# A change to a kernel

A Trainium2 kernel in raw Bass. Each change is traced through the code before it is run; then its result is given, and at the end why.

## The inputs

From the reference program:

~~~python
kernel_name = 'mk_flamingo_gated_d1_seqx_r4_48e99e'
~~~

The reference program's inputs, by name, type and shape:

~~~text
x: float32 [4, 1024, 256]
ctx_1024: float32 [4, 77, 256]
_lenS2: int32 [4]
g_xattn: float32 [1]
g_ffn: float32 [1]
L0_xattn_W: float32 [256, 256]
L0_xattn_b: float32 [256]
L0_ffn_router_w: float32 [8, 256]
L0_ffn_w_gate: float32 [8, 512, 256]
L0_ffn_w_up: float32 [8, 512, 256]
L0_ffn_w_down: float32 [8, 256, 512]
~~~

## The kernel

This version passes the check below. Parts that the changes do not touch are left out, as marked.

~~~python
import concourse.bass as bass
from concourse import mybir
from contextlib import ExitStack
F32 = mybir.dt.float32
F32R = mybir.dt.float32r
F16 = mybir.dt.float16
BF16 = mybir.dt.bfloat16
I32 = mybir.dt.int32
U32 = mybir.dt.uint32
ALU = mybir.AluOpType
ACT = mybir.ActivationFunctionType
AX = mybir.AxisListType
P = 128
BATCH, SEQ, D = 4, 1024, 256
CTX = 77
NE, HID, TOPK = 8, 512, 2
N = BATCH * SEQ
DC, HC = D // P, HID // P
G = 4
GROUPS = N // (G * P)
NT = N // P
QT = SEQ // P
KR = 96
OW = D + NE
EPS = 1e-5
MASKED = -float(2 ** 100)
TILES = (TOPK * N - NE) // P + NE
TW = TILES + 1
UNITS = TOPK * NT
CU = TOPK * G
ROW = D + NE
CW = D
XR = 8
AHEAD = 6
TURNS = (TILES - 2) // XR
HALF_CODE = N // 2
DOWN = 2 * HID
HALVES, HW = DC, DOWN + HC // DC * D
CUTS = 4
PIECE = HALVES * HW // CUTS
EARLY, LATE = 3, 3
XS = 5
RANKS = G * NE
COUNTS, LIST = 2 * RANKS, P
def moe_flamingo(nc, x, xT, ctx_rows, ctxT, lens, g_x, g_f, w_rows, wT, b_row, b_col, router, weights, out):
    xn_rows = nc.dram_tensor("xn_rows", (N + P, ROW), F32, kind="Internal").ap()
    es = ExitStack()
    with es:
        def sb(name, shape, dt=F32, stack=es):
            return stack.enter_context(nc.sbuf_tensor(name, shape, dt))
        def pb(name, shape, stack):
            return stack.enter_context(nc.psum_tensor(name, shape, F32))
        def sem(name):
            return es.enter_context(nc.semaphore(name))
        ident = sb("ident", [P, P])
        gates = sb("gates", [P, 2])
        tile_expert = sb("tile_expert", [1, TILES], I32)
        skewed = sb("skewed", [1, 1], I32)
        tiles_used = sb("tiles_used", [1, 1], I32)
        pad_tile = sb("pad_tile", [P, ROW])
        idx = sb("idx", [P, TILES], I32)
        lo = ExitStack()
        raw = [sb(f"raw{h}", [P, NE, HW], F32, lo) for h in range(HALVES)]
        lo.close()
        first_half = ExitStack()
        sb("raw0_before", [P, (NE - LATE) * HW], F32, first_half)
        qrow = sb("qrow", [1, N], BF16, first_half)
        qpos = sb("qpos", [1, SEQ], F16, first_half)
        krow = sb("krow", [1, BATCH * KR], BF16, first_half)
        squares = sb("squares", [P, G, D], F32, first_half)
        brow = sb("brow", [1, OW], F32, first_half)
        first_half.close()
        second_half = ExitStack()
        sb("raw1_before", [P, (2 * NE - LATE) * HW], F32, second_half)
        xTg = sb("xTg", [P, 2, DC, G * P], F32, second_half)
        ex = sb("ex", [P, 2, G, CTX], F32, second_half)
        exn = sb("exn", [P, 2, G, CTX], F32, second_half)
        ctxT_sb = sb("ctxT_sb", [P, DC, BATCH * CTX], F32, second_half)
        wT_sb = sb("wT_sb", [P, DC, OW], F32, second_half)
        second_half.close()
        w_low = [sb(f"w_low{h}", [P, NE * HW], F32R) for h in range(HALVES)]
        li = ExitStack()
        sb("first_experts", [P, EARLY * HW], F32, li)
        at_low = sb("at_low", [P, UNITS, P], F16, li)
        at_tile = sb("at_tile", [P, UNITS, TW], F16, li)
        li.close()
        w_high0 = sb("w_high0", [P, NE * HW], F32R)
        a = ExitStack()
        kr = sb("kr", [KR, BATCH, D], F32, a)
        w_sb = sb("w_sb", [P, DC, D], F32, a)
        xg = sb("xg", [P, XS * G, D], F32, a)
        pay = sb("pay", [P, 2, G, ROW], F32, a)
        vw = sb("vw", [CTX, BATCH, OW], F32, a)
        krT = sb("krT", [P, BATCH, DC, KR], F32, a)
        bcol = sb("bcol", [P, DC], F32, a)
        ones_row = sb("ones_row", [1, CTX], F32, a)
        kst = sb("kst", [KR, BATCH, 6], F32, a)
        kmv = sb("kmv", [KR, BATCH, 2], F32, a)
        lens_i = sb("lens_i", [1, BATCH], I32, a)
        lens_f = sb("lens_f", [1, BATCH], F32, a)
        graw = sb("graw", [P, 2], F32, a)
        kpos = sb("kpos", [1, CTX], F32, a)
        tri = sb("tri", [P, P], BF16, a)
        ones = sb("ones", [P, P], BF16, a)
        iota_e = sb("iota_e", [P, NE], F32, a)
        iota_p = sb("iota_p", [P, P], F16, a)
        iota_t = sb("iota_t", [P, TW], F16, a)
        code = sb("code", [P, NT], F32, a)
        pad_row = sb("pad_row", [P, 1], F32, a)
        negmean = sb("negmean", [P, 2, G], F32, a)
        ssq = sb("ssq", [P, 2, G], F32, a)
        mv = sb("mv", [P, G, 2], F32, a)
        mx = sb("mx", [P, 2, G], F32, a)
        ve = sb("ve", [P, 2, 2 * G], F32, a)
        lnv = sb("lnv", [P, 2 * G], F32, a)
        rt0 = sb("rt0", [P, 2 * G], F32, a)
        rt0v = sb("rt0v", [P, 2 * G], F32, a)
        rt0c = sb("rt0c", [P, 2 * G], F32, a)
        rt = sb("rt", [P, 2, 2 * G], F32, a)
        nb = sb("nb", [P, 2, G], F32, a)
        sr = sb("sr", [P, 2, G, NE], F32, a)
        rs = sb("rs", [P, 2, G], F32, a)
        rg = sb("rg", [P, 2, G], F32, a)
        eT = sb("eT", [CTX, G * P], F32, a)
        lg1 = sb("lg1", [P, G, NE], F32, a)
        lg = sb("lg", [P, G, NE], F32, a)
        st2 = sb("st2", [P, G, 6], F32, a)
        rstd2 = sb("rstd2", [P, 2, G], F32, a)
        nmr2 = sb("nmr2", [P, 2, G], F32, a)
        m8 = sb("m8", [P, G, NE], F32, a)
        mi = sb("mi", [P, G, NE], U32, a)
        oh = sb("oh", [P, GROUPS, TOPK, G, NE], F32, a)
        picks = sb("picks", [P, GROUPS, G, NE], BF16, a)
        pairs = sb("pairs", [P, 2, NE], F32, a)
        npicks = sb("npicks", [P, NE], F32, a)
        carry = sb("carry", [P, GROUPS + 1, NE], BF16, a)
        dl = sb("dl", [P, G], F32, a)
        ed = sb("ed", [P, 2, G], F32, a)
        ed1 = sb("ed1", [P, G], F32, a)
        rw = sb("rw", [P, G], F32, a)
        wk = sb("wk", [P, TOPK, G], F32, a)
        cw = sb("cw", [P, TOPK, G, NE], F32, a)
        po = sb("po", [P, TOPK, G, NE], F32, a)
        rank = sb("rank", [P, UNITS], I32, a)
        low_i = sb("low_i", [P, CU], I32, a)
        low = sb("low", [P, UNITS], F32, a)
        high = sb("high", [P, UNITS], I32, a)
        starts = sb("starts", [P, UNITS, NE], F32, a)
        first = sb("first", [P, UNITS], F32, a)
        col = sb("col", [P, UNITS], F32, a)
        sign = sb("sign", [P, TILES], F32, a)
        size = sb("size", [P, TILES], F32, a)
        none = sb("none", [P, TILES], F32, a)
        shift = sb("shift", [P, TILES], F32, a)
        need = sb("need", [1, NE], F32, a)
        skew_f = sb("skew_f", [1, 1], F32, a)
        soon = sb("soon", [1, NE], F32, a)
        J = sb("J", [1, TILES], F32, a)
        nti = sb("nti", [P, NE], I32, a)
        nts = sb("nts", [P, NE], I32, a)
        ntf = sb("ntf", [P, NE], F32, a)
        cum = sb("cum", [P, NE], F32, a)
        start = sb("start", [P, NE], F32, a)
        one8 = sb("one8", [P, NE], F32, a)
        past = sb("past", [1, TILES, NE], F32, a)
        tex = sb("tex", [1, TILES], F32, a)
        S = pb("S", [P, 2, 512], a)
        ET = pb("ET", [P, 512], a)
        L = pb("L", [P, 512], a)
        O = pb("O", [P, G, 512], a)
# ... lines 171 to 177 left out
        XT = pb("XT", [P, 2, 512], es)
        GT = pb("GT", [P, 512], es)
        UP = pb("UP", [P, 512], es)
        HT = pb("HT", [P, 512], es)
        Y = pb("Y", [P, 2, 512], es)
# ... lines 183 to 201 left out
        dve_steps = sem("dve_steps")
# ... lines 203 to 227 left out
        low_ready = sem("low_ready")
        counts_ready = sem("counts_ready")
        tile_hot = sem("tile_hot")
        list_ready = sem("list_ready")
        idx_ready = sem("idx_ready")
        tables_ready = sem("tables_ready")
# ... lines 234 to 257 left out
        KEYS, GATES, VALUES = 16 * 2, 16 * 2, 16 * 5
        def slot_of(g):
            return g % XS * G
        def rows(g, t):
            return xg[:, slot_of(g) + t]
        def last_tiles(eng, tile):
            used = eng.value_load(tiles_used[:], min_val=TOPK * N // P, max_val=TILES)
            def rest(j):
                if j < TILES:
                    with eng.If(used > j):
                        tile(j)
                        rest(j + 1)
            rest(TURNS * XR)
            return used
        block = es.enter_context(nc.Block())
        @block.sync
        def _(sp):
# ... lines 275 to 278 left out
            def load_x(g):
                sp.dma_start(xg[:, slot_of(g):slot_of(g) + G], x_v[:, g * G:(g + 1) * G, :]
                             ).then_inc(x_loaded[g % 3], 16)
            def load_xT(g):
                sp.dma_start(xTg[:, g % 2], xT_v[:, :, g * G * P:(g + 1) * G * P]).then_inc(xT_loaded[g % 2], 16)
            def load_weights(e, done):
                for h in range(HALVES):
                    sp.dma_start(raw[h][:, e, :], weights[e, :, h]).then_inc(done, 16)
            def store_xn(g):
                sp.wait_ge(rows_ready, g + 1)
                sp.dma_start(xn_v[:, g * G:(g + 1) * G, :], pay[:, g % 2]).then_inc(xn_stored[g % 2], 16)
# ... lines 290 to 318 left out
            load_weights(EARLY + 1, raw_late)
            sp.wait_ge(tables_ready, 1)
            is_skewed = sp.value_load(skewed[:], min_val=0, max_val=1)
            with sp.If(is_skewed == 1):
# ... lines 323 to 331 left out
            for s in range(XR):
                sp.wait_ge(tile_loaded[s], 16 * ((TILES - 1 - s) // XR + 1))
            used = sp.value_load(tiles_used[:], min_val=TOPK * N // P, max_val=TILES)
            sp.wait_ge(y_added, 16 * used + Y_ADDED0)
            sp.sem_inc(passed_sp)
        @block.gpsimd
        def _(pool):
            gp = nc.gpsimd
            exact = dict(allow_small_or_imprecise_dtypes=True)
            gp.memset(ident[:], 1.0)
            gp.memset(krT[:, :, :, CTX + NE:KR], 1.0)
            gp.memset(krow[:], 0.0)
            gp.memset(one8[:], 1.0).then_inc(pool_consts, 1)
            pool.wait_ge(pool_consts, 1)
            gp.affine_select(out=ident[:], in_=ident[:], pattern=[[-1, P]], compare_op=ALU.is_equal,
                             fill=0.0, base=0, channel_multiplier=1).then_inc(pool_consts, 1)
            gp.iota(kpos[:], [[1, CTX]], base=0, channel_multiplier=0, **exact)
            gp.iota(qpos[:], [[1, SEQ]], base=0, channel_multiplier=0, **exact)
            pool.wait_ge(lens_loaded, 16)
            gp.tensor_copy(lens_f[:], lens_i[:]).then_inc(pool_consts, 1)
            pool.wait_ge(pool_consts, 3)
            for b in range(BATCH):
                gp.tensor_scalar(krow[:, b * KR:b * KR + CTX], kpos[:], lens_f[:, b:b + 1], MASKED,
                                 ALU.is_ge, ALU.mult)
            for b in range(BATCH):
                gp.tensor_scalar(qrow[:, b * SEQ:(b + 1) * SEQ], qpos[:], lens_f[:, b:b + 1], None, ALU.is_ge
                                 ).then_inc(masks_ready, 1)
            gp.memset(tri[:], 1.0)
            gp.memset(ones[:], 1.0)
            gp.memset(carry[:, 0], 0.0)
            gp.memset(pad_tile[:], 0.0).then_inc(pool_consts, 1)
            pool.wait_ge(pool_consts, 4)
            gp.affine_select(out=tri[:], in_=tri[:], pattern=[[1, P]], compare_op=ALU.is_gt,
                             fill=0.0, base=0, channel_multiplier=-1)
            gp.iota(code[:, 0:NT // 2], [[P, NT // 2]], base=1, channel_multiplier=1, **exact)
            gp.iota(code[:, NT // 2:NT], [[-P, NT // 2]], base=-1, channel_multiplier=-1, **exact)
            gp.iota(pad_row[:], [[1, 1]], base=N + 1, channel_multiplier=1, **exact)
            gp.iota(iota_e[:], [[1, NE]], base=0, channel_multiplier=0, **exact)
            gp.iota(iota_p[:], [[1, P]], base=0, channel_multiplier=0, **exact)
            gp.iota(iota_t[:], [[1, TW]], base=0, channel_multiplier=0, **exact)
            gp.iota(J[:], [[1, TILES]], base=0, channel_multiplier=0, **exact)
            gp.iota(need[:], [[CUTS, NE]], base=2, channel_multiplier=0, **exact).then_inc(pool_consts, 1)
            gp.dma_start(xn_rows[N:N + P, :], pad_tile[:]).then_inc(pads_stored, 16)
            gp.dma_start(out[N:N + P, :], pad_tile[:, 0:D]).then_inc(y_added, Y_ADDED0)
            pool.wait_ge(gates_ready, 1)
            done = [0]
            def step(ins):
                done[0] += 1
                ins.then_inc(pool_steps, 1)
                pool.wait_ge(pool_steps, done[0])
            def scaled_exp(g):
                q = g % 2
                pool.wait_ge(exp_ready, g + 1)
                pool.wait_ge(recip_ready, g + 1)
                if g >= 2:
                    pool.wait_ge(expT_ready, g - 1)
                for t in range(G):
                    last = gp.tensor_scalar(exn[:, q, t], ex[:, q, t], rg[:, q, t:t + 1], gates[:, 0:1],
                                            ALU.mult, ALU.mult)
                last.then_inc(exn_ready, 1)
            def normed_rows(k):
                q = k % 2
                pool.wait_ge(bias2_ready, k + 1)
                if k >= 2:
                    pool.wait_ge(xn_stored[q], 16 * (k // 2))
                for t in range(G):
                    gp.tensor_scalar(pay[:, q, t, 0:D], rows(k, t), rstd2[:, q, t:t + 1], nmr2[:, q, t:t + 1],
                                     ALU.mult, ALU.add)
            def routed(k):
                q = k % 2
                pool.wait_ge(chosen, k + 1)
                gp.tensor_tensor(picks[:, k], oh[:, k, 0], oh[:, k, 1], ALU.add).then_inc(picks_ready, 1)
                pool.wait_ge(gap_exp_ready, k + 1)
                gp.tensor_scalar(ed1[:], ed[:, q], 1.0, None, ALU.add).then_inc(gap_sum_ready, 1)
                pool.wait_ge(picks_ready, k + 1)
                step(gp.tensor_tensor(pairs[:], picks[:, k, 0:2], picks[:, k, 2:4], ALU.add))
                step(gp.tensor_tensor(npicks[:], pairs[:, 0], pairs[:, 1], ALU.add))
                if k > 0:
                    pool.wait_ge(carry_ready, k)
                gp.tensor_tensor(carry[:, k + 1], carry[:, k], npicks[:], ALU.add).then_inc(carry_ready, 1)
            def weighed(k):
                q = k % 2
                both = [P, TOPK, G, NE]
                pool.wait_ge(share_ready, k + 1)
                step(gp.tensor_scalar(wk[:, 0], rw[:], gates[:, 1:2], None, ALU.mult))
                step(gp.tensor_tensor(wk[:, 1], wk[:, 0], ed[:, q], ALU.mult))
                step(gp.tensor_tensor(cw[:], oh[:, k], wk[:].unsqueeze(3).to_broadcast(both), ALU.mult))
                gp.tensor_tensor(pay[:, q, :, CW:ROW], cw[:, 0], cw[:, 1], ALU.add).then_inc(rows_ready, 1)
            scaled_exp(0)
            scaled_exp(1)
# ... lines 422 to 427 left out
            def gather(j):
                if j >= XR:
                    pool.wait_ge(y_ready, j - XR + 1)
                gp.indirect_dma_start(out=xt[:, j % XR, :], out_offset=None, in_=xn_rows,
                                      in_offset=bass.IndirectOffsetOnAxis(ap=idx[:, j:j + 1], axis=0)
                                      ).then_inc(tile_loaded[j % XR], 16)
            def add(j):
                pool.wait_ge(y_ready, j + 1)
                pool.wait_ge(y_added, 16 * j + Y_ADDED0)
                gp.indirect_dma_start(out=out, out_offset=bass.IndirectOffsetOnAxis(ap=idx[:, j:j + 1], axis=0),
                                      in_=y[:, j % 2, :], in_offset=None, compute_op=ALU.add).then_inc(y_added, 16)
            pool.wait_ge(pads_stored, 16)
            for r in range(2):
                pool.wait_ge(xn_stored[r], 16 * GROUPS // 2)
                pool.wait_ge(x2_stored[r], 16 * GROUPS // 2)
            pool.wait_ge(y_added, Y_ADDED0)
            pool.wait_ge(idx_ready, 1)
            for j in range(AHEAD):
                gather(j)
# ... lines 447 to 452 left out
        def _(act):
            def load(dst, src, done):
                act.dma_start(dst, src).then_inc(done, 16)
# ... lines 456 to 474 left out
            def sum_squares(g):
                act.wait_ge(x_loaded[g % 3], 16 * (g // 3 + 1))
                act.wait_ge(negmean_ready, g + 1)
                for t in range(G):
                    last = nc.scalar.activation(squares[:, t], rows(g, t), ACT.Square, bias=negmean[:, g % 2, t:t + 1],
                                                accum_out=ssq[:, g % 2, t:t + 1])
                last.then_inc(ssq_ready, 1)
            def inverse_sqrt(n):
                act.wait_ge(var_ready, n + 1)
                nc.scalar.activation(lnv[:], ve[:, n % 2], ACT.Ln).then_inc(ln_ready, 1)
                act.wait_ge(ln_ready, n + 1)
                nc.scalar.activation(rt0[:], lnv[:], ACT.Exp, scale=-0.5).then_inc(rsqrt_ready, 1)
            def exponentials(g):
                q = g % 2
                act.wait_ge(negmax_ready, g + 1)
                for t in range(G):
                    last = nc.scalar.activation(ex[:, q, t], S[:, q, t * KR:t * KR + CTX], ACT.Exp,
                                                bias=nb[:, q, t:t + 1], scale=rt[:, q, t:t + 1],
                                                accum_out=rs[:, q, t:t + 1])
                last.then_inc(exp_ready, 1)
            def copy_expT(g):
                act.wait_ge(expT_ready, g + 1)
                nc.scalar.copy(eT[:], ET[0:CTX, :]).then_inc(expT_copied, 1)
            def exp_gap(k):
                act.wait_ge(gap_ready, k + 1)
                nc.scalar.activation(ed[:, k % 2], dl[:], ACT.Exp, scale=float(D) ** 0.5).then_inc(gap_exp_ready, 1)
            sum_squares(0)
            inverse_sqrt(0)
# ... lines 503 to 511 left out
            for k in range(GROUPS):
# ... lines 513 to 518 left out
                if k + 2 < GROUPS:
                    copy_expT(k + 2)
            def cut_high(e, h, at, size):
                return nc.scalar.copy(w_high[h][:, bass.ds(e * HW + at, size)],
                                      raw[h][:, bass.ds(e, 1), at:at + size].rearrange("p e n -> p (e n)"))
            def cut_all_high(e):
                for h in range(HALVES):
                    last = cut_high(e, h, 0, HW)
                last.then_inc(weight_high, 1)
# ... lines 528 to 530 left out
            def tile_highs(j, s):
                act.wait_ge(tileT_ready, j + 1)
                nc.scalar.copy(xtT[:, s % 2, 0], XT[:, s % 2, 0:D]).then_inc(tile_high, 1)
            def silu(j, s):
                act.wait_ge(gate_ready, j + 1)
                nc.scalar.activation(hid[:], GT[:], ACT.Silu).then_inc(silu_ready, 1)
            def hidden_highs(j):
                act.wait_ge(hiddenT_ready, j + 1)
                nc.scalar.copy(hT[:, 0], HT[:]).then_inc(hidden_high, 1)
            def weigh(j, s, e):
                act.wait_ge(down_ready, j + 1)
                act.wait_ge(y_added, 16 * (j - 1) + Y_ADDED0)
                nc.scalar.mul(y[:, s % 2], Y[:, s % 2, 0:D], xt[:, s, bass.ds(e + CW, 1)]).then_inc(y_ready, 1)
            act.wait_ge(tables_ready, 1)
            is_skewed = act.value_load(skewed[:], min_val=0, max_val=1)
            with act.If(is_skewed == 1):
                act.wait_ge(raw_late, 16 * HALVES * (NE - EARLY) + RAW_LATE0)
                act.wait_ge(idx_ready, 1)
                for r in range(2):
                    act.wait_ge(xn_stored[r], 16 * GROUPS // 2)
# ... lines 551 to 555 left out
            silu(0, 0)
            def turn(j, s, after=2, piece_of=None):
                hidden_highs(j)
                e = act.value_load(tile_expert[0:1, bass.ds(j, 1)], min_val=0, max_val=NE - 1)
                if after > 0:
                    silu(j + 1, s + 1)
                if after > 1:
                    tile_highs(j + 2, s + 2)
                if piece_of is not None:
                    with act.If(is_skewed == 0):
                        at = s % CUTS * PIECE
                        cut_high(piece_of, at // HW, at % HW, PIECE).then_inc(weight_high, 1)
                weigh(j, s, e)
# ... lines 569 to 581 left out
        def _(dve):
# ... lines 583 to 585 left out
            def per_expert(a):
                return a.unsqueeze(2).to_broadcast([P, G, NE])
# ... lines 588 to 600 left out
            for b in range(BATCH):
                ts(kr[:, b], kr[:, b], kmv[:, b, 0:1], None, ALU.subtract).then_inc(keys_centred, 1)
            dve.wait_ge(pool_consts, 5)
            steps = [0]
            def mark(ins):
                steps[0] += 1
                ins.then_inc(dve_steps, 1)
                return steps[0]
            def after(step):
                dve.wait_ge(dve_steps, step)
            def by_tile(g):
                return S[:, g % 2, 0:G * KR].rearrange("p (t k) -> p t k", t=G)
            def negated_means(g):
                dve.wait_ge(scores_ready, g + 1)
                ts(negmean[:, g % 2], by_tile(g)[:, :, CTX + NE], -1.0 / D, None, ALU.mult).then_inc(negmean_ready, 1)
            def maxima(g):
                return mark(v.tensor_reduce(mx[:, g % 2], by_tile(g)[:, :, 0:CTX], axis=AX.X, op=ALU.max))
            def router_part(g):
                v.tensor_copy(sr[:, g % 2], by_tile(g)[:, :, CTX:CTX + NE])
            def first_variances(g):
                dve.wait_ge(ssq_ready, g + 1)
                return ts(ve[:, g % 2, 0:G], ssq[:, g % 2], float(D) * EPS, None, ALU.add)
            def refine(n):
                q = n % 2
                dve.wait_ge(rsqrt_ready, n + 1)
                after(mark(stt(out=rt0v[:], in0=rt0[:], scalar=-0.5, in1=ve[:, q], op0=ALU.mult, op1=ALU.mult)))
                after(mark(tt(out=rt0c[:], in0=rt0v[:], in1=rt0[:], op=ALU.mult)))
                after(mark(stt(out=rt[:, q], in0=rt0c[:], scalar=1.5, in1=rt0[:], op0=ALU.add, op1=ALU.mult)))
            def negated_maxima(g):
                q = g % 2
                stt(out=nb[:, q], in0=mx[:, q], scalar=-1.0, in1=rt[:, q, 0:G],
                    op0=ALU.mult, op1=ALU.mult).then_inc(negmax_ready, 1)
            def reciprocal_sums(g):
                dve.wait_ge(exp_ready, g + 1)
                v.reciprocal(rg[:, g % 2], rs[:, g % 2]).then_inc(recip_ready, 1)
            def share(k):
                dve.wait_ge(gap_sum_ready, k + 1)
                v.reciprocal(rw[:], ed1[:]).then_inc(share_ready, 1)
            def own_ranks(k):
                dve.wait_ge(ranks_ready, k + 1)
                at = k % 2 * RANKS
                ranks = L[:, at:at + RANKS].rearrange("p (t e) -> p t e", t=G)
                return mark(tt(out=po[:], in0=oh[:, k], in1=ranks.unsqueeze(1).to_broadcast(both), op=ALU.mult))
            def unit_ranks(k, own):
                after(own)
                with nc.allow_low_precision(reason="whole numbers below 2**24, summed in float32"):
                    return mark(v.tensor_reduce(rank[:, k * CU:(k + 1) * CU].rearrange("p (c t) -> p c t", c=TOPK),
                                                po[:], axis=AX.X, op=ALU.add))
            def low_bits(k, ranked):
                after(ranked)
                return mark(v.tensor_single_scalar(low_i[:], rank[:, k * CU:(k + 1) * CU], P - 1, ALU.bitwise_and))
            def low_places(k, masked):
                after(masked)
                return mark(v.tensor_copy(low[:, k * CU:(k + 1) * CU], low_i[:]))
            def at_lows(k):
                for u in range(CU):
                    n = k * G + u % G
                    last = ts(at_low[:, k * CU + u], iota_p[:], low[:, k * CU + u:k * CU + u + 1], code[:, n:n + 1],
                              ALU.is_equal, ALU.mult)
                last.then_inc(low_ready, 1)
            negated_means(0)
            router_part(0)
            maxima(0)
            first_variances(0).then_inc(var_ready, 1)
            negated_means(1)
            router_part(1)
            refine(0)
            negated_maxima(0)
            reduced = maxima(1)
            first_variances(1).then_inc(var_ready, 1)
            reciprocal_sums(0)
            refine(1)
            after(reduced)
            negated_maxima(1)
            reciprocal_sums(1)
            for k in range(GROUPS):
                q, n = k % 2, k + 2
                more = n < GROUPS
# ... lines 679 to 681 left out
                for t in range(0, G, 2):
                    pair = xg[:, at + t:at + t + 2]
                    added.append(mark(tt(out=pair, in0=O[:, t:t + 2, 0:D], in1=pair, op=ALU.add)))
                tt(out=lg1[:], in0=O[:, :, D:OW], in1=sr[:, q], op=ALU.add).then_inc(attn_used, 1)
                if more:
                    negated_means(n)
# ... lines 688 to 701 left out
                after(moments)
                ts(ve[:, q, G:2 * G], mv[:, :, 1], EPS, float(D), ALU.add, ALU.mult).then_inc(var_ready, 1)
                if more:
                    router_part(n)
# ... lines 706 to 712 left out
                logits = mark(tt(out=lg[:], in0=lg1[:], in1=per_expert(rt[:, q, G:2 * G]), op=ALU.mult))
                root = mark(ts(rstd2[:, q], rt[:, q, G:2 * G], float(D) ** 0.5, None, ALU.mult))
                after(logits)
                for t in range(G):
                    last = v.max(m8[:, t], lg[:, t])
                largest = mark(last)
                after(root)
                stt(out=nmr2[:, q], in0=mv[:, :, 0], scalar=-1.0, in1=rstd2[:, q],
                    op0=ALU.mult, op1=ALU.mult).then_inc(bias2_ready, 1)
                after(largest)
                tt(out=dl[:], in0=m8[:, :, 1], in1=m8[:, :, 0], op=ALU.subtract).then_inc(gap_ready, 1)
                for t in range(G):
                    last = v.max_index(mi[:, t], m8[:, t], lg[:, t])
# ... lines 726 to 728 left out
                after(found)
                tt(out=oh[:, k], in0=iota_e[:].unsqueeze(1).unsqueeze(1).to_broadcast(both),
                   in1=mi[:, :, 0:TOPK].rearrange("p t e -> p e t").unsqueeze(3).to_broadcast(both),
                   op=ALU.is_equal).then_inc(chosen, 1)
                if k > 0:
                    ranked = unit_ranks(k - 1, own)
# ... lines 735 to 743 left out
            ranked = unit_ranks(last_group, own_ranks(last_group))
            placed = low_places(last_group, low_bits(last_group, ranked))
            high_bits = mark(v.tensor_single_scalar(high[:], rank[:], P.bit_length() - 1, ALU.logical_shift_right))
            dve.wait_ge(counts_ready, 1)
            counted = mark(ts(nti[:], L[:, COUNTS:COUNTS + NE], float(P - 1), None, ALU.add))
            after(placed)
            at_lows(last_group)
            after(counted)
            after(mark(v.tensor_single_scalar(nts[:], nti[:], P.bit_length() - 1, ALU.logical_shift_right)))
            after(mark(v.tensor_copy(ntf[:], nts[:])))
            after(mark(v.tensor_tensor_scan(cum[:], one8[:], ntf[:], 0.0, ALU.mult, ALU.add)))
            begun = mark(tt(out=start[:], in0=cum[:], in1=ntf[:], op=ALU.subtract))
            after(begun)
            after(mark(tt(out=starts[:], in0=oh[:].rearrange("p g c t e -> p (g c t) e"),
                          in1=start[:].unsqueeze(1).to_broadcast([P, UNITS, NE]), op=ALU.mult)))
            after(mark(v.tensor_reduce(first[:], starts[:], axis=AX.X, op=ALU.add)))
            after(high_bits)
            after(mark(tt(out=col[:], in0=first[:], in1=high[:], op=ALU.add)))
            for u in range(UNITS):
                last = ts(at_tile[:, u], iota_t[:], col[:, u:u + 1], None, ALU.is_equal)
                if u % CU == CU - 1:
                    last.then_inc(tile_hot, 1)
            passed = mark(tt(out=past[:], in0=J[:].unsqueeze(2).to_broadcast([1, TILES, NE]),
                             in1=cum[0:1, :].unsqueeze(1).to_broadcast([1, TILES, NE]), op=ALU.is_ge))
            early = mark(tt(out=soon[:], in0=start[0:1, :], in1=need[:], op=ALU.is_lt))
            after(passed)
            owner = mark(v.tensor_reduce(tex[:], past[:], axis=AX.X, op=ALU.add))
            after(early)
            any_early = mark(v.tensor_reduce(skew_f[:], soon[0:1, 1:NE], axis=AX.X, op=ALU.max))
            v.tensor_copy(tiles_used[:], cum[0:1, NE - 1:NE])
            after(owner)
            ts(tile_expert[:], tex[:], float(NE - 1), None, ALU.min)
            after(any_early)
            v.tensor_copy(skewed[:], skew_f[:]).then_inc(tables_ready, 1)
            dve.wait_ge(list_ready, 1)
            listed = L[:, LIST:LIST + TILES]
            upper = mark(ts(sign[:], listed, 0.0, -2.0, ALU.is_lt, ALU.mult))
            empty = mark(ts(none[:], listed, 0.0, pad_row[:], ALU.is_equal, ALU.mult))
            after(upper)
            sized = mark(stt(out=size[:], in0=sign[:], scalar=1.0, in1=listed, op0=ALU.add, op1=ALU.mult))
            after(empty)
            shifted = mark(stt(out=shift[:], in0=sign[:], scalar=-float(N // 4), in1=none[:], op0=ALU.mult, op1=ALU.add))
            after(sized)
            after(shifted)
            stt(out=idx[:], in0=size[:], scalar=-1.0, in1=shift[:], op0=ALU.add, op1=ALU.add).then_inc(idx_ready, 1)
            def cut_low(e, h, at, size):
                return tt(out=w_low[h][:, bass.ds(e * HW + at, size)],
                          in0=raw[h][:, bass.ds(e, 1), at:at + size].rearrange("p e n -> p (e n)"),
                          in1=w_high[h][:, bass.ds(e * HW + at, size)].bitcast(F32), op=ALU.subtract)
            def cut_all_low(e):
                dve.wait_ge(weight_high, e + 1)
                for h in range(HALVES):
                    cut_low(e, h, 0, HW)
            cut_all_low(0)
            def tile_lows(j, s):
                dve.wait_ge(tile_high, j + 1)
                tt(out=xtT[:, s % 2, 1], in0=XT[:, s % 2, 0:D], in1=xtT[:, s % 2, 0].bitcast(F32),
                   op=ALU.subtract).then_inc(tile_low, 1)
            def gate_up(j, s):
                dve.wait_ge(up_ready, j + 1)
                tt(out=hid[:], in0=hid[:], in1=UP[:], op=ALU.mult).then_inc(hidden_ready, 1)
            def hidden_lows(j):
                dve.wait_ge(hidden_high, j + 1)
                tt(out=hT[:, 1], in0=HT[:], in1=hT[:, 0].bitcast(F32), op=ALU.subtract).then_inc(hidden_low, 1)
            is_skewed = dve.value_load(skewed[:], min_val=0, max_val=1)
            with dve.If(is_skewed == 1):
                for e in range(1, NE):
                    cut_all_low(e)
            tile_lows(0, 0)
            tile_lows(1, 1)
            dve.wait_ge(silu_ready, 1)
            gate_up(0, 0)
            def turn(j, s, after=2, piece_of=None):
                hidden_lows(j)
                if after > 1:
                    tile_lows(j + 2, s + 2)
                if after == 1:
                    dve.wait_ge(silu_ready, j + 2)
                if after > 0:
                    gate_up(j + 1, s + 1)
                if piece_of is not None:
                    with dve.If(is_skewed == 0):
                        dve.wait_ge(weight_high, j + 2)
# ... lines 827 to 831 left out
            for s in range(XR):
                turn(XR * (NE // 2 - 1) + s, s, piece_of=NE - 1 if s < CUTS else None)
            with dve.Fori(NE // 2, TURNS) as i:
                for s in range(XR):
                    turn(XR * i + s, s)
            last_tiles(dve, lambda j: turn(j, j % XR, TILES - 1 - j))
        @block.tensor
        def _(pe):
            mm = nc.tensor.matmul
            pe.wait_ge(pool_consts, 2)
            for b, bank in enumerate((S[:, 0], S[:, 1], ET, O[:, 0])):
                pe.wait_ge(keys_centred, b + 1)
                for c in range(DC):
                    last = nc.tensor.transpose(bank[:, c * KR:(c + 1) * KR], kr[:, b, c * P:(c + 1) * P],
                                               ident[0:KR, 0:KR])
                last.then_inc(krT_ready, 1)
            pe.wait_ge(krT_copied, BATCH)
            def scores(g):
                q, b = g % 2, g * G // QT
                pe.wait_ge(masks_ready, b + 1)
                pe.wait_ge(xT_loaded[q], 16 * (g // 2 + 1))
                if g >= 2:
                    pe.wait_ge(exp_ready, g - 1)
                for t in range(G):
                    bank = S[:, q, t * KR:(t + 1) * KR]
# ... lines 857 to 861 left out
            scores(0)
            pe.wait_ge(values_loaded, VALUES)
            pe.wait_ge(setup_steps, 1)
            routerT = krT[:, 0, :, CTX:CTX + NE]
            for dc in range(DC):
# ... lines 867 to 872 left out
            scores(1)
            pe.wait_ge(wr_copied, 1)
            for b in range(BATCH):
                for c in range(DC):
                    mm(O[0:CTX, b, 0:OW], ctxT_sb[:, c, b * CTX:(b + 1) * CTX], wT_sb[:, c],
                       start=(c == 0), stop=False)
                mm(O[0:CTX, b, 0:OW], ones_row[:], brow[:], start=False, stop=True).then_inc(vw_ready, 1)
            def transpose_exp(g):
                pe.wait_ge(exn_ready, g + 1)
                for t in range(G):
                    last = nc.tensor.transpose(ET[0:CTX, t * P:(t + 1) * P], exn[:, g % 2, t], ident[:])
                last.then_inc(expT_ready, 1)
            def attention(g):
                b = g * G // QT
                pe.wait_ge(expT_copied, g + 1)
                for t in range(G):
                    last = mm(O[:, t, 0:OW], eT[:, t * P:(t + 1) * P], vw[:, b, :], start=True, stop=True)
                last.then_inc(attn_ready, 1)
            def ranks(k):
                pe.wait_ge(picks_ready, k + 1)
                at = k % 2 * RANKS
                to = L[:, at:at + RANKS].rearrange("p (t e) -> p t e", t=G)
                mm(to, ones[:], carry[:, k].unsqueeze(1).to_broadcast([P, G, NE]), start=True, stop=False)
                for t in range(G - 1):
                    mm(to[:, t + 1:G], ones[:], picks[:, k, t:t + 1].to_broadcast([P, G - 1 - t, NE]),
                       start=False, stop=False, skip_group_check=True)
                mm(to, tri[:], picks[:, k], start=False, stop=True).then_inc(ranks_ready, 1)
            transpose_exp(0)
            pe.wait_ge(vw_copied, BATCH)
            attention(0)
            transpose_exp(1)
            scores(2)
            for k in range(GROUPS):
                if k + 1 < GROUPS:
                    pe.wait_ge(attn_used, k + 1)
                    attention(k + 1)
                if k > 0:
                    ranks(k - 1)
                if k + 3 < GROUPS:
                    scores(k + 3)
                if k + 2 < GROUPS:
                    transpose_exp(k + 2)
            pe.wait_ge(carry_ready, GROUPS)
            mm(L[:, COUNTS:COUNTS + NE], ones[:], carry[:, GROUPS], start=True, stop=True).then_inc(counts_ready, 1)
            ranks(GROUPS - 1)
            pe.wait_ge(low_ready, GROUPS)
            for k in range(GROUPS):
                pe.wait_ge(tile_hot, k + 1)
                for u in range(k * CU, (k + 1) * CU):
                    last = mm(L[:, LIST:LIST + TW], at_low[:, u], at_tile[:, u], start=(u == 0), stop=(u == UNITS - 1))
            last.then_inc(list_ready, 1)
            def expert(j):
                return pe.value_load(tile_expert[0:1, bass.ds(j, 1)], min_val=0, max_val=NE - 1)
            def transpose_tile(s):
                for c in range(DC):
                    last = nc.tensor.transpose(XT[:, s % 2, c * P:(c + 1) * P], xt[:, s % XR, c * P:(c + 1) * P], ident[:])
                last.then_inc(tileT_ready, 1)
            parts = (w_high, w_low)
            HI_LO = ((0, 0), (0, 1), (1, 0))
            def first_layer(bank, s, e, k):
                for c in range(DC):
                    for n, (px, pw) in enumerate(HI_LO):
                        last = mm(bank[:], xtT[:, s % 2, px, c * P:(c + 1) * P],
                                  parts[pw][c][:, bass.ds(e * HW + k * HID, HID)],
                                  start=(c == 0 and n == 0), stop=(c == DC - 1 and n == 2))
                return last
            def gate(j, s, e):
                pe.wait_ge(tile_low, j + 1)
                first_layer(GT, s, e, 0).then_inc(gate_ready, 1)
            def up(j, s, e):
                first_layer(UP, s, e, 1).then_inc(up_ready, 1)
            def transpose_hidden(j, s):
                pe.wait_ge(hidden_ready, j + 1)
                for c in range(HC):
                    last = nc.tensor.transpose(HT[:, c * P:(c + 1) * P], hid[:, c * P:(c + 1) * P], ident[:])
                last.then_inc(hiddenT_ready, 1)
            def down(j, s, e):
                pe.wait_ge(hidden_low, j + 1)
                for px in range(2):
                    for c in range(HC):
                        for pw in range(2 - px):
                            last = mm(Y[:, s % 2, 0:D], hT[:, px, c * P:(c + 1) * P],
                                      parts[pw][c // (HC // DC)][:, bass.ds(e * HW + DOWN + c % (HC // DC) * D, D)],
                                      start=(px == 0 and c == 0 and pw == 0), stop=(px == 1 and c == HC - 1))
                last.then_inc(down_ready, 1)
            def turn(j, s, turns, e=None, e1=None, after=2):
                e2 = None
                transpose_hidden(j, s)
                if after > 0:
                    if e1 is None:
                        e1 = expert(j + 1)
                    gate(j + 1, s + 1, e1)
                if after > 1:
                    pe.wait_ge(tile_loaded[(s + 2) % XR], 16 * (turns + 1 + (s + 2) // XR))
                    transpose_tile(s + 2)
                if after > 0:
# ... lines 969 to 974 left out
                return e1, e2
            pe.wait_ge(tables_ready, 1)
            e = expert(0)
            for j in range(2):
                pe.wait_ge(tile_loaded[j], 16)
                transpose_tile(j)
            gate(0, 0, e)
# ... lines 982 to 987 left out
            def tile(j):
                known[:] = turn(j, j % XR, TURNS, *known, TILES - 1 - j)
            last_tiles(pe, tile)
def kernel(x, ctx_1024, _lenS2, g_xattn, g_ffn, L0_xattn_W, L0_xattn_b, L0_ffn_router_w, L0_ffn_w_gate,
# ... lines 992 to 997 left out
    W = np.asarray(L0_xattn_W)
    b = np.asarray(L0_xattn_b)
    def by_chunk(w):
        e, rows_, cols = w.shape
        return w.reshape(e, rows_ // P, P, cols).transpose(0, 2, 1, 3)
# ... lines 1003 to 1015 left out
    for name, a in laid_out.items():
        a = np.ascontiguousarray(a)
        arrays[f"in_{name}"] = a
        args.append(nc.dram_tensor(f"in_{name}", a.shape, mybir.dt.from_np(a.dtype), kind="ExternalInput").ap())
    args.append(nc.dram_tensor("out_rows", (N + P, D), F32, kind="ExternalOutput").ap())
# ... lines 1021 to 1024 left out
~~~

## The check

Each version is built for the chip and then run in the instruction-level simulator with its race detector on. The run must end, and the outputs must be finite and agree with the reference within bounds. A version can fail by a data race, a semaphore race, a deadlock, NaN or inf, wrong values, a read of memory that it has not written, or a refusal by the build. The simulator fills memory that was never written with NaN and refuses most reads of bytes that still belong to an earlier tile.

## Change 1, to the kernel above

~~~diff
--- before.py
+++ after.py
@@ -28,6 +28,7 @@
 TW = TILES + 1
 UNITS = TOPK * NT
 CU = TOPK * G
+CHUNK = 2 * CU
 ROW = D + NE
 CW = D
 XR = 8
@@ -81,8 +82,10 @@
         w_low = [sb(f"w_low{h}", [P, NE * HW], F32R) for h in range(HALVES)]
         li = ExitStack()
         sb("first_experts", [P, EARLY * HW], F32, li)
-        at_low = sb("at_low", [P, UNITS, P], F16, li)
-        at_tile = sb("at_tile", [P, UNITS, TW], F16, li)
+        at_low = sb("at_low", [P, GROUPS, P, CU], F16, li)
+        at_tile = sb("at_tile", [P, UNITS // CHUNK, TW, CHUNK], F16, li)
+        iota_p = sb("iota_p", [P, P, CU], F16, li)
+        iota_t = sb("iota_t", [P, TW, CHUNK], F16, li)
         li.close()
         w_high0 = sb("w_high0", [P, NE * HW], F32R)
         a = ExitStack()
@@ -103,9 +106,8 @@
         tri = sb("tri", [P, P], BF16, a)
         ones = sb("ones", [P, P], BF16, a)
         iota_e = sb("iota_e", [P, NE], F32, a)
-        iota_p = sb("iota_p", [P, P], F16, a)
-        iota_t = sb("iota_t", [P, TW], F16, a)
-        code = sb("code", [P, NT], F32, a)
+        hot = sb("hot", [P, P, CU], F16, a)
+        code = sb("code", [P, GROUPS, TOPK, G], F16, a)
         pad_row = sb("pad_row", [P, 1], F32, a)
         negmean = sb("negmean", [P, 2, G], F32, a)
         ssq = sb("ssq", [P, 2, G], F32, a)
@@ -143,11 +145,11 @@
         po = sb("po", [P, TOPK, G, NE], F32, a)
         rank = sb("rank", [P, UNITS], I32, a)
         low_i = sb("low_i", [P, CU], I32, a)
-        low = sb("low", [P, UNITS], F32, a)
+        low = sb("low", [P, UNITS], F16, a)
         high = sb("high", [P, UNITS], I32, a)
         starts = sb("starts", [P, UNITS, NE], F32, a)
         first = sb("first", [P, UNITS], F32, a)
-        col = sb("col", [P, UNITS], F32, a)
+        col = sb("col", [P, UNITS], F16, a)
         sign = sb("sign", [P, TILES], F32, a)
         size = sb("size", [P, TILES], F32, a)
         none = sb("none", [P, TILES], F32, a)
@@ -363,12 +365,14 @@
             pool.wait_ge(pool_consts, 4)
             gp.affine_select(out=tri[:], in_=tri[:], pattern=[[1, P]], compare_op=ALU.is_gt,
                              fill=0.0, base=0, channel_multiplier=-1)
-            gp.iota(code[:, 0:NT // 2], [[P, NT // 2]], base=1, channel_multiplier=1, **exact)
-            gp.iota(code[:, NT // 2:NT], [[-P, NT // 2]], base=-1, channel_multiplier=-1, **exact)
+            for h, sign_of in ((0, 1), (1, -1)):
+                gp.iota(code[:, h * GROUPS // 2:(h + 1) * GROUPS // 2],
+                        [[sign_of * G * P, GROUPS // 2], [0, TOPK], [sign_of * P, G]],
+                        base=sign_of, channel_multiplier=sign_of, **exact)
             gp.iota(pad_row[:], [[1, 1]], base=N + 1, channel_multiplier=1, **exact)
             gp.iota(iota_e[:], [[1, NE]], base=0, channel_multiplier=0, **exact)
-            gp.iota(iota_p[:], [[1, P]], base=0, channel_multiplier=0, **exact)
-            gp.iota(iota_t[:], [[1, TW]], base=0, channel_multiplier=0, **exact)
+            gp.iota(iota_p[:], [[1, P], [0, CU]], base=0, channel_multiplier=0, **exact)
+            gp.iota(iota_t[:], [[1, TW], [0, CHUNK]], base=0, channel_multiplier=0, **exact)
             gp.iota(J[:], [[1, TILES]], base=0, channel_multiplier=0, **exact)
             gp.iota(need[:], [[CUTS, NE]], base=2, channel_multiplier=0, **exact).then_inc(pool_consts, 1)
             gp.dma_start(xn_rows[N:N + P, :], pad_tile[:]).then_inc(pads_stored, 16)
@@ -653,11 +657,12 @@
                 after(masked)
                 return mark(v.tensor_copy(low[:, k * CU:(k + 1) * CU], low_i[:]))
             def at_lows(k):
-                for u in range(CU):
-                    n = k * G + u % G
-                    last = ts(at_low[:, k * CU + u], iota_p[:], low[:, k * CU + u:k * CU + u + 1], code[:, n:n + 1],
-                              ALU.is_equal, ALU.mult)
-                last.then_inc(low_ready, 1)
+                def of_unit(v):
+                    return v.unsqueeze(1).to_broadcast([P, P, CU])
+                after(mark(tt(out=hot[:], in0=iota_p[:], in1=of_unit(low[:, k * CU:(k + 1) * CU]), op=ALU.is_equal)))
+                tt(out=at_low[:, k], in0=hot[:], in1=of_unit(code[:, k].rearrange("p c t -> p (c t)")),
+                   op=ALU.mult).then_inc(low_ready, 1)
+                dve.wait_ge(low_ready, k + 1)
             negated_means(0)
             router_part(0)
             maxima(0)
@@ -759,10 +764,21 @@
             after(mark(v.tensor_reduce(first[:], starts[:], axis=AX.X, op=ALU.add)))
             after(high_bits)
             after(mark(tt(out=col[:], in0=first[:], in1=high[:], op=ALU.add)))
-            for u in range(UNITS):
-                last = ts(at_tile[:, u], iota_t[:], col[:, u:u + 1], None, ALU.is_equal)
-                if u % CU == CU - 1:
-                    last.then_inc(tile_hot, 1)
+            for c in range(UNITS // CHUNK):
+                tt(out=at_tile[:, c], in0=iota_t[:],
+                   in1=col[:, c * CHUNK:(c + 1) * CHUNK].unsqueeze(1).to_broadcast([P, TW, CHUNK]),
+                   op=ALU.is_equal).then_inc(tile_hot, 1)
+            dve.wait_ge(list_ready, 1)
+            listed = L[:, LIST:LIST + TILES]
+            upper = mark(ts(sign[:], listed, 0.0, -2.0, ALU.is_lt, ALU.mult))
+            empty = mark(ts(none[:], listed, 0.0, pad_row[:], ALU.is_equal, ALU.mult))
+            after(upper)
+            sized = mark(stt(out=size[:], in0=sign[:], scalar=1.0, in1=listed, op0=ALU.add, op1=ALU.mult))
+            after(empty)
+            shifted = mark(stt(out=shift[:], in0=sign[:], scalar=-float(N // 4), in1=none[:], op0=ALU.mult, op1=ALU.add))
+            after(sized)
+            after(shifted)
+            stt(out=idx[:], in0=size[:], scalar=-1.0, in1=shift[:], op0=ALU.add, op1=ALU.add).then_inc(idx_ready, 1)
             passed = mark(tt(out=past[:], in0=J[:].unsqueeze(2).to_broadcast([1, TILES, NE]),
                              in1=cum[0:1, :].unsqueeze(1).to_broadcast([1, TILES, NE]), op=ALU.is_ge))
             early = mark(tt(out=soon[:], in0=start[0:1, :], in1=need[:], op=ALU.is_lt))
@@ -775,17 +791,6 @@
             ts(tile_expert[:], tex[:], float(NE - 1), None, ALU.min)
             after(any_early)
             v.tensor_copy(skewed[:], skew_f[:]).then_inc(tables_ready, 1)
-            dve.wait_ge(list_ready, 1)
-            listed = L[:, LIST:LIST + TILES]
-            upper = mark(ts(sign[:], listed, 0.0, -2.0, ALU.is_lt, ALU.mult))
-            empty = mark(ts(none[:], listed, 0.0, pad_row[:], ALU.is_equal, ALU.mult))
-            after(upper)
-            sized = mark(stt(out=size[:], in0=sign[:], scalar=1.0, in1=listed, op0=ALU.add, op1=ALU.mult))
-            after(empty)
-            shifted = mark(stt(out=shift[:], in0=sign[:], scalar=-float(N // 4), in1=none[:], op0=ALU.mult, op1=ALU.add))
-            after(sized)
-            after(shifted)
-            stt(out=idx[:], in0=size[:], scalar=-1.0, in1=shift[:], op0=ALU.add, op1=ALU.add).then_inc(idx_ready, 1)
             def cut_low(e, h, at, size):
                 return tt(out=w_low[h][:, bass.ds(e * HW + at, size)],
                           in0=raw[h][:, bass.ds(e, 1), at:at + size].rearrange("p e n -> p (e n)"),
@@ -916,10 +921,11 @@
             mm(L[:, COUNTS:COUNTS + NE], ones[:], carry[:, GROUPS], start=True, stop=True).then_inc(counts_ready, 1)
             ranks(GROUPS - 1)
             pe.wait_ge(low_ready, GROUPS)
-            for k in range(GROUPS):
-                pe.wait_ge(tile_hot, k + 1)
-                for u in range(k * CU, (k + 1) * CU):
-                    last = mm(L[:, LIST:LIST + TW], at_low[:, u], at_tile[:, u], start=(u == 0), stop=(u == UNITS - 1))
+            for c in range(UNITS // CHUNK):
+                pe.wait_ge(tile_hot, c + 1)
+                for u in range(c * CHUNK, (c + 1) * CHUNK):
+                    last = mm(L[:, LIST:LIST + TW], at_low[:, u // CU, :, u % CU], at_tile[:, c, :, u % CHUNK],
+                              start=(u == 0), stop=(u == UNITS - 1))
             last.then_inc(list_ready, 1)
             def expert(j):
                 return pe.value_load(tile_expert[0:1, bass.ds(j, 1)], min_val=0, max_val=NE - 1)
~~~

### Trace

1. The diff, in order.
   - `CHUNK = 2 * CU` = 16 is new.
   - `at_low` becomes [P, 8, 128, 8] and `at_tile` [P, 4, 72, 16]. `iota_p` and `iota_t` widen and move from `a` to `li`.
   - `hot` is added to `a`. `code` becomes F16 [P, 8, 2, 4]; `low` and `col` become F16.
   - Pool writes the new `code`, `iota_p` and `iota_t`.
   - `at_lows` becomes two DVE operations with a wait on `low_ready`.
   - `at_tile` is built by four operations, each incrementing `tile_hot`.
   - The block that ends in `idx_ready` moves ahead of the block that ends in `tables_ready`.
   - PE reads `at_low` and `at_tile` with strides and waits for `tile_hot` up to 4.

2. Does `li` still lie inside `w_high0`? TILES = 8184 // 128 + 8 = 71, TW = 72, UNITS = 64, HW = 1536. `w_high0` has 8 × 1536 × 4 = 49152 bytes per partition. In `li`, `first_experts` takes 18432, `at_low` 8·128·8·2 = 16384, `at_tile` 4·72·16·2 = 9216, `iota_p` 2048 and `iota_t` 2304: 48384 together. That leaves 768 bytes before `a`.

3. Can ACT write `w_high0` over the moved iotas while they are needed? They lie above byte 44032, in expert 7; `at_low` starts at expert 3. The skewed branch waits with `act.wait_ge(idx_ready, 1)`. The other branch cuts pieces in turns that need gathered tiles, and gathers wait for `idx_ready`. That follows `list_ready`, so all four `at_tile` operations and all 64 matmuls are done. The early cut of expert 0 ends far below byte 18432.

4. Space in `a`. Removed: 256 (`iota_p`) + 144 (`iota_t`). `code` stays at 128 bytes. `hot` adds 2048; `low` and `col` each lose 128. Net +1392. Adding the printed tensors gives about 60104 for `a`, 147456 for the three weight buffers, 2152 for the small ones before them: about 209712, a few hundred more with rounding. The Trainium skill's SBUF page gives about 208 KiB usable, 212992 bytes. Against that figure about 3 KiB remain.

5. Pool's constants. For h = 0, `code[:, 0:4]` gets 1 + p + 512k + 128t, repeated over the two choices. At k = 3, t = 3, p = 127 this is 1 + 127 + 1536 + 384 = 2048, still exact in F16. For h = 1, `code[:, 4:8]` gets the negatives, restarting at −1, as the old second half did. Each pattern has three free dimensions matching the slice. `iota_p` holds values to 127, `iota_t` to 71. All precede the fifth `pool_consts` increment, on `need`; DVE passes `dve.wait_ge(pool_consts, 5)` first.

6. `at_lows(0)`: `low[:, 0:8]` broadcasts to [P, 128, 8], comparing unit u along the last axis with row values 0..127. The first operation is closed by `after(mark(...))` before `hot` is read. The second writes `at_low[:, 0]`, increments `low_ready` to 1, and DVE waits for 1 before `hot` can be rewritten. Middle trip k = 4: wait for 5. Last k = 7: wait for 8, the value PE waits for. DVE alone increments, so the wait cannot block.

7. Does unit order survive? `rank` is written as "p (c t)" per group; `low` copies it; `code[:, k]` is flattened as "p c t -> p (c t)". `col` comes from "p (g c t) e". PE takes `at_low[:, u // CU, :, u % CU]` and `at_tile[:, c, :, u % CHUNK]`. u = 0 gives (0, 0) and (0, 0); u = 37 gives (4, 5) and (2, 5); u = 63 gives (7, 7) and (3, 15). Both operands are [128, ·] with only free-dimension steps, 8 and 16 elements, and the partition stays in dim 0. The same products accumulate.

8. F16 `col`: `first` + `high` is at most 71, exact. An add of float32 inputs into a narrower output already occurs in `picks`, so that form is accepted by this builder. `tile_hot` reaches 4; PE waits for 1, 2, 3, 4, so no wait hangs.

9. Does moving `list_ready` up form a cycle? DVE has issued `low_ready` = 8 and `tile_hot` = 4 before waiting. PE's list loop needs only those, then increments `list_ready`. PE's wait for `tables_ready` comes after it. ACT and SP wait for `tables_ready`, and nothing DVE waits for in between comes from them.

10. Bank L. Counts were read by `counted` and awaited before the list matmuls, which `tile_hot` holds back. `listed` is read after `list_ready`. A later overlay by `UP` is written after PE's wait for `tables_ready`, now following both reads.

11. The moved block loosens one order: `idx_ready` no longer implies that the tables are done. Pool gathers tiles 0..5 into `xt` while DVE may still use `need`, `soon`, `J`, `cum`, `start`, `past`, `tex` in `a`. Do these share bytes? The allocations of `xt` and its neighbours are in left-out lines 171 to 177, so no printed line settles it.
   If `w_high1` takes the first 49152 bytes of `a`'s space (expert 0 exactly covers `kr` and `w_sb`) and `xt` follows, slots 0..5 span 49152..55488. In `a`, `need` begins near 57004 and `past` near 57548. Slot 6 would end at 56544, still below. Slot 7, to 57600, would touch `J`; in a loop that adds tile 0 before gathering tile 7, `y_ready` implies `tables_ready`. That loop is left out too. Under this placement there is no overlap.

12. Who else relied on the old order? Pool's `value_load` of `tiles_used` is in `last_tiles`; if that follows `add` calls, as on the other engines, `pool.wait_ge(y_ready, ...)` orders it through ACT's `act.wait_ge(tables_ready, 1)`. Those call lines are left out. Of the other `a` bytes under `xt`, `oh`, `picks`, `carry`, `rank`, `low`, `starts`, `first` and `col` were last read before `idx_ready`, each through a mark or through PE's `list_ready`.

13. Weighing: operand shapes, exactness, counts and the `hot` reuse all close. The riskiest access is the early gather into `xt` beside the later table operations. A data race there is possible only under another layout of the unseen lines. On the printed lines, `idx_ready` after `list_ready` protects what the gathers would cover, and the forecast is a pass.

Verdict before the run: it passes the check (chance of passing: 80 in 100).

### Result

The version failed with a data race.

~~~text
RaceCondition: Single-core race (core 0)
READ(skewed) without proper synchronization with prior op WRITE(skewed) which is DVE instruction #374, but this READ is only synchronized with DVE instructions through #371.
Prior Instruction I-3146 : DVE TensorCopy wait:S[dve_steps]>=159 out=[dt.int32@skewed_set:[[1, 1], [1, 1]]] in=[dt.float32@skew_f_set:[[1, 1], [1, 1]]]  update:S[tables_ready]++1
Current Instruction I-3151 : DVE TensorLoad out=[R[DVE_tmp_load_skewed_3150]] in=[dt.int32@skewed_set:[[1, 1], [1, 1]]] 
~~~

## Trying a fix

The message names DVE's own `dve.value_load(skewed[:], ...)`: it is synchronized only through DVE instruction #371, while the copy that writes `skewed` is #374. That copy follows `after(any_early)` and increments `tables_ready`, which DVE never awaits. In the kernel before the change, the `idx_ready` block came after the copy, and `after(sized)` and `after(shifted)` waited for later marked DVE operations, so the copy was covered in passing. Change 1 moved that block ahead; only `cut_all_low(0)` now stands between, and its wait on `weight_high` counts ACT's work. The repair can make DVE wait for the copy's own increment. A wait for `tables_ready` at 1, directly before the load, does so, keeps the moved block in place and also covers the earlier copy to `tiles_used`, which `last_tiles` reads on DVE.

~~~diff
--- before.py
+++ after.py
@@ -811,4 +811,5 @@
                 dve.wait_ge(hidden_high, j + 1)
                 tt(out=hT[:, 1], in0=HT[:], in1=hT[:, 0].bitcast(F32), op=ALU.subtract).then_inc(hidden_low, 1)
+            dve.wait_ge(tables_ready, 1)
             is_skewed = dve.value_load(skewed[:], min_val=0, max_val=1)
             with dve.If(is_skewed == 1):
~~~

DVE issues the only printed increment of `tables_ready` before the new wait, so the load of `skewed` is ordered after its write and the wait needs no other engine. No count or space total changes. The remaining risk is that a gather, released earlier by `idx_ready`, fills bytes of `xt` shared with `need`, `past` or `J`; that placement rests on left-out lines. A pass is the likelier outcome. Chance of passing: 82 in 100.

The patched version passed the check.

The run confirms that the wait closes the race on `skewed` and that no further fault shows in the simulator; the patched version was not run on a chip. The patch cures the fault: DVE awaits the increment of the copy it depends on, and the moved block stays in place. It settles nothing about where `xt` lies, which rests on left-out lines. The printed lines show no second place that needs the same wait.

## Why change 1 failed

The deciding rule is that an engine's program order does not prove its own earlier write finished before a later load. The Trainium skill agrees: its VectorE page says the drain does not make a same-engine read-after-write safe, and its PSUM page says the sequencer waits only for dispatch, not completion. Before the change, `after(upper)` and `after(empty)` already protected the load. On a chip a stale flag could be loaded, and DVE could branch differently from ACT and SP (not run).

The trace in hindsight. Step 12 went wrong. It asks "Who else relied on the old order?" and answers only with Pool's `value_load` of `tiles_used` and bytes under `xt`. DVE's own `value_load(skewed[:])`, printed further down the same DVE program, is never visited. Step 9 lists ACT, SP and PE waiting for `tables_ready`; all three do wait before loading. DVE was tacitly taken as ordered by program order. Listing the four `after(...)` waits that left the stretch between write and load would have shown that only the `weight_high` wait remained.

Step 11's possible overlap of `xt` with the table operands was not reported. The patched version keeps that order and passed the simulator check, which settles nothing about the chip. The recounted sums hold: 48384 bytes in `li`, 768 spare, net +1392 in `a`. Step 8's precedent is loose: `picks` adds two float32 operands on Pool, while `col` adds the int32 `high` to float32 `first` on DVE; the pass of the patched version shows that the builder accepts the form and that the values agree. Step 13 named the wrong access as the riskiest and forecast a pass without the read of `skewed` on DVE.

To carry over. When a block of waits moves from between an engine's write and that same engine's later read of the bytes, a `value_load` included, check that some remaining wait or an explicit drain still proves the write complete; the engine's program order does not.
